# A change to a kernel

A Trainium2 kernel in Tile. Each change is traced through the code before it is run; then its result is given, and at the end why.

## The inputs

From the reference program:

~~~python
kernel_name = 'mk_xattn_seq_d1_seqx_r2_f32fa6'
~~~

The reference program's inputs, by name, type and shape:

~~~text
x: float32 [2, 2048, 640]
ctx_768: float32 [2, 128, 384]
L0_xattn_Wq: float32 [640, 640]
L0_xattn_Wk: float32 [384, 640]
L0_xattn_Wv: float32 [384, 640]
L0_xattn_Wq_ca: float32 [4, 640]
L0_xattn_Wk_ca: float32 [384, 640]
L0_xattn_Wv_ca: float32 [384, 640]
L0_xattn_Wout: float32 [640, 640]
L0_xattn_b_out: float32 [640]
~~~

## The kernel

This version passes the check below. Parts that the changes do not touch are left out, as marked.

~~~python
from contextlib import ExitStack
import concourse.bass as bass
import concourse.tile as tile
from concourse import mybir
from concourse.masks import make_identity
from concourse._compat import with_exitstack
F32 = mybir.dt.float32
F32R = mybir.dt.float32r
AF = mybir.ActivationFunctionType
ALU = mybir.AluOpType
AX = mybir.AxisListType
P = 128
HEADS = 8
T = 4
class Event:
    def __init__(self):
        self.t = None
class Room:
    def __init__(self, n):
        self.at = [0.0] * n
    def when(self, n):
        free = sorted(t for t in self.at if t is not None)
        return free[n - 1] if len(free) >= n else None
    def take(self, n):
        order = sorted((t, i) for i, t in enumerate(self.at) if t is not None)[:n]
# ... lines 26 to 28 left out
class Do:
    def __init__(self, engine, fn, after=None, needs=(), frees=(), marks=(), rank=None, mode=None):
        self.engines = (engine,) if isinstance(engine, str) else engine
        self.fn, self.after, self.needs, self.frees = fn, after, needs, frees
        self.marks, self.rank, self.slots, self.value, self.mode = marks, rank, [], None, mode
class Fork:
# ... lines 35 to 51 stand in the diff
    }
# ... lines 53 to 95 stand in the diff
        while True:
            try:
                op = task.gen.send(value)
            except StopIteration:
                return
            if isinstance(op, Do):
                break
            value = self.begin(op.gen, op.rank)
        op.task, op.at = task, Event()
        op.wait = [task.last] if op.after is None else [self.event(k) for k in op.after]
        op.order = task.rank if op.rank is None else op.rank
        task.last = op.at
        for e in op.engines:
            self.queue[e].append(op)
    def change(self, mode):
        if mode is None or mode == self.mode:
            return 0.0
        return self.LEAVE if self.mode == self.WHOLE else self.SWITCH if mode == self.WHOLE else self.ANOTHER
    def order(self, op):
        return (op.order() if callable(op.order) else op.order) + op.task.more
    def ready(self, op):
        t = 0.0
        for e in op.wait:
            if e.t is None:
                return None
            t = max(t, e.t)
        for room, n in op.needs:
            free = room.when(n)
            if free is None:
# ... lines 125 to 127 left out
    def run(self):
        while any(self.queue.values()):
            best = None
            for e in self.ENGINES:
                found = [(max(r, self.free[e], self.now), op) for op in self.queue[e] if (r := self.ready(op)) is not None]
                if found:
                    t = min(x[0] for x in found)
                    t, op = min(
                        (x for x in found if x[0] <= t + 1e-9),
                        key=lambda x: self.order(x[1]) + self.change(x[1].mode),
                    )
                    if best is None or t < best[0]:
# ... lines 140 to 142 left out
    def issue(self, t, engine, op):
        for e in op.engines:
            self.queue[e].remove(op)
        self.now, self.spent, self.landed, self.engine = t, 0.0, None, engine
# ... lines 147 to 150 left out
        end = t + self.spent + self.TAIL[engine] if self.landed is None else self.landed
        self.log.append((engine, t, t + self.spent, end, op.fn.__qualname__))
        op.at.t = end
# ... lines 154 to 157 left out
        self.go_on(op.task, op)
    def pin(self, ins):
        self.tc.keep_in_program_order(ins)
    def _mode(self, rows, cols):
        mode = tuple(32 if n <= 32 else 64 if n <= 64 else 128 for n in (rows, cols))
        if mode != self.mode or self.idle:
            self.spent += self.START.get(mode, 0.0)
            self.spent += self.DRAIN.get((self.mode, mode), self.DRAINS.get(self.mode, 0.1))
        self.mode, self.idle = mode, False
    def matmul(self, out, lhsT, rhs, **kw):
        rows, cols = lhsT.shape
        wide = rows > 64 and cols > 64
        for c in range(0, cols, 32) if wide else (0,):
            strip = slice(c, c + 32 if wide else cols)
            self.pin(self.nc.tensor.matmul(out[strip], lhsT[:, strip], rhs, **kw))
        n = 1
        for size in rhs.shape[1:]:
            n *= size
        self._mode(rows, 32 if wide else cols)
        at_once = (P // self.mode[0]) * (P // self.mode[1])
        one = lhsT.dtype == F32R
        self.spent += self.slow() * (1 if one else 2) * max(n / 1.2, 107) / 1e3 / at_once * (4 if wide else 1)
# ... lines 180 to 189 left out
    def __getattr__(self, name):
        side, _, what = name.partition("_")
        engine = {"v": self.nc.vector, "a": self.nc.scalar, "g": self.nc.gpsimd}[side]
        base, each = {"v": (0.06, 1.04), "a": (0.13, 0.77), "g": (0.1, 2.1)}[side]
        base += self.MORE.get(name, 0.0)
# ... lines 195 to 210 left out
    def dma(self, out, in_, us, issue=0.45, more=2.8):
        self.pin(self.nc.sync.dma_start(out, in_))
        self.spent += issue
        self.channel = max(self.channel, self.now + self.spent) + us
        self.landed = self.channel + more
# ... lines 216 to 230 left out
):
    nc = tc.nc
    B, S, H = x.shape
# ... lines 234 to 236 left out
    NCH = H // P
    NCC = CAD // P
    NST = S // P
    NSB = S // 512
    HALF = H // 2
# ... lines 242 to 246 left out
    R = D2 - P
    G = 32
    ONE = Y + T
    MAX = 4 * T
    VH = 2 * R
    VR = D - VH
    UNITS = B * NST // 2
    FAST, SPARE, IDLE = 2, 0, 14
    N2 = 3 * G + 2 * B * T
    MB = 4e-6 * P
    desk = Desk(tc)
    matmul, transpose, copy, dma = desk.matmul, desk.transpose, desk.copy, desk.dma
    EITHER = ("ACT", "DVE")
    const = ctx.enter_context(tc.tile_pool(name="const", bufs=1))
    xrow = ctx.enter_context(tc.tile_pool(name="xrow", bufs=1))
    xqp = ctx.enter_context(tc.tile_pool(name="xqp", bufs=1))
    hbm = ctx.enter_context(tc.tile_pool(name="hbm", bufs=1, space=bass.MemoryType.DRAM))
    ps = ctx.enter_context(tc.tile_pool(name="ps", bufs=1, space=bass.MemoryType.PSUM))
    banks, xslots, qslots, rows, staging = Room(4), Room(2), Room(3), Room(0), Room(1)
# ... lines 266 to 268 left out
    eas, es, ebs, pTs, sums = Room(2), Room(2), Room(1), Room(0), Room(0)
# ... lines 270 to 291 left out
    band(quarter, [[-R, 4]], R)
    ones4 = const.tile([P, 4], F32, name="ones4")
    band(ones4, [[-G, 4]], 1, -ONE)
# ... lines 295 to 308 left out
    wq4 = const.tile([P, NCH, P], F32, name="wq4")
    wout_sb = const.tile([P, NCH, H], F32, name="wout_sb")
    wyz = const.tile([P, B, 4, G], F32, name="wyz")
    wyz4 = const.tile([P, B, 4, G], F32, name="wyz4")
# ... lines 313 to 324 left out
    sp = sp_stack.enter_context(tc.tile_pool(name="setup", bufs=1))
# ... lines 326 to 348 left out
        for row in range(0, P, T):
            if row % G < MAX:
                desk.g_dma_start(ca0[row : row + T, :], enc[b, NK:, :])
        desk.landed = desk.now + desk.spent + 3.0
# ... lines 353 to 368 left out
    def first_loads():
# ... lines 370 to 386 left out
        def last():
# ... lines 388 to 410 left out
    def evacuate(dst, src, at=None, **kw):
# ... lines 412 to 423 left out
    def idle_work():
# ... lines 425 to 427 left out
        to, at = op.value
        for n in range(IDLE):
            def product():
# ... lines 431 to 455 left out
    def x_first():
        op = yield Do("NONE", lambda at: wide_rows[at[0]], [], needs=[(first_rows, 1)])
        at, last = op.slots[0][0], op.value[:, : 4 * P].rearrange("p (k s) -> p k s", k=4)
# ... lines 459 to 565 left out
    def y_weights():
        yield Do("NONE", lambda: None, ["caT", ("w", "kca")])
        op = yield Do(
            "PE", lambda at: by_groups(at[0], "p2_kca", cadT, w_c["kca"]),
# ... lines 570 to 578 left out
        wide = sp.tile([P, 2, 4, VR], F32, name="wide")
# ... lines 580 to 617 left out
        pa, at = op.value, op.slots[0]
# ... lines 619 to 649 left out
    def wq_turned():
# ... lines 651 to 671 left out
    def keys():
# ... lines 673 to 677 left out
        for c in (NCH - 1, *range(NCH - 1)):
            def product(s, c=c):
# ... lines 680 to 700 left out
        at = op.slots[0][0]
# ... lines 702 to 720 left out
    def gather_rows():
        STEPS = P * NUM // DEN + 1
# ... lines 723 to 725 left out
        steps = sp.tile([P, NST, STEPS], F32, tag="a2", name="steps")
# ... lines 727 to 742 left out
    def load_wout():
# ... lines 744 to 749 left out
        def last():
# ... lines 751 to 754 left out
    def values_weights():
# ... lines 756 to 758 left out
            "PE", lambda at: by_groups(at[0], "pvca", caT, w_c["vca"]), [("w", "vca"), "caT"],
# ... lines 760 to 766 left out
        yield Do(EITHER, out_of, frees=[(banks, op.slots[0][0])])
# ... lines 768 to 776 left out
        op = yield Do("PE", turned, needs=[(banks, 1)])
# ... lines 778 to 784 left out
        for u in range(2):
            cols = slice(u * HALF, (u + 1) * HALF)
            def product(at, u=u, cols=cols):
                pw = bank(at[0], f"pw2_{u}")[:, :HALF]
                by_blocks("v", (pw, lambda c: wout_sb[:, c, cols], True))
                return pw
            op = yield Do(
                "PE", product, ["blk v"] + [("wout", k) for k in range(3)], needs=[(banks, 1)]
            )
            yield evacuate(
                w2_sb[:N2, cols], op.value[:N2], op.slots[0][0], after=[op.at], marks=[("w2", u)]
            )
    def text_values():
        op = yield load_w("v", Wv, after=[("w", "k")])
# ... lines 799 to 802 left out
        for b in range(B):
            for u in range(2):
                def product(at, b=b, u=u):
# ... lines 806 to 813 left out
                op = yield Do("PE", product, [("w", "v"), "caT"], needs=[(banks, 1)])
# ... lines 815 to 825 left out
                yield Fork(one(Do(
# ... lines 827 to 833 left out
    def open_late():
# ... lines 835 to 841 left out
        yield Do(
            "POOL", go, ["v done", "keys", "query", "wy 1", "wy 0", ("w2", 0), ("w2", 1), "wz"],
# ... lines 844 to 847 left out
    def staged(xi):
        return (
            xi[:, : 4 * 4 * P].rearrange("p (c r a) -> p c r a", c=4, a=R),
            xi[:, 4 * 4 * P :].rearrange("p (r a) -> p r a", a=R),
        )
    def x_load(b, sb, after):
        op = yield Do(
            "SP", lambda at: xrow.tile([P, 4 * H], F32, tag="xz", name=f"xi_{b}_{sb}"), after, needs=[(staging, 1)]
# ... lines 856 to 858 left out
        v = rows_512.rearrange("(r s) (c d) -> s c r d", s=R, c=4)
        w = rows_512.rearrange("(r s) n -> s r n", s=R)
        for i in range(4):
            part = slice(R * i, R * (i + 1))
            d0 = VR + R * i
            yield Do("SP", lambda: dma(most[part], v[:, :, :, d0 : d0 + R], 2.2, 1.3), [])
            def between_pairs():
                if i:
                    dma(rest[part], w[:, :, D2 * i - VR : D2 * i + VR], 0.6, 0.6)
                else:
                    dma(rest[part, :, :VR], w[:, :, H - VR :], 0.6, 0.6)
                    dma(rest[part, :, VR:], w[:, :, :VR], 0.6, 0.6)
            op = yield Do("SP", between_pairs, [])
        landed = op.at
        desk.event(("xi", b, sb)).t = landed.t
# ... lines 874 to 876 left out
        t, at = op.value, op.slots[0][0]
        for k in range(5):
# ... lines 879 to 885 left out
            yield Do(
                "DVE", turn, [landed], frees=[(staging, 0)] if k == 4 else [],
# ... lines 888 to 890 left out
    def queries(n, after, first=False):
        b, sb = divmod(n, NSB)
        yield Do("NONE", lambda: None, after)
        t, at = xt[b, sb]
        def room(s):
            q_of[n] = q_slot(s[0], f"q_{n}"), s[0]
        if first:
            yield Do("NONE", room, after, needs=[(qslots, 1)])
# ... lines 899 to 901 left out
            for i in range(NCH):
                def part(i=i):
# ... lines 904 to 907 left out
                op = yield Do("PE", part, [*after, ("wq", i)])
            for c in range(3):
                yield Fork(one(evacuate(q[:, c, :], pq[c], three[c], after=[op.at], marks=[("qc", n, c)])), 4)
        for c in range(3 if first else 0, NCH):
            def part(s, z=None, c=c):
                if z:
                    room(z)
                pq = bank(s[0], f"pq_{n}_{c}")
                for i in range(2):
                    matmul(pq, wq_of(i, c), t[:, :, i, :], start=(i == 0), stop=False)
                return pq
            own = [(qslots, 1)] if n not in q_of else []
            op = yield Do("PE", part, [*after, "wq4"], needs=[(banks, 1), *own], mode=(P, 32))
            pq, s, q = op.value, op.slots[0][0], q_of[n][0]
            for i0, i1 in ((2, 4), (4, NCH)):
                def part(c=c, i0=i0, i1=i1):
                    for i in range(i0, i1):
                        matmul(pq, wq_of(i, c), t[:, :, i, :], start=False, stop=(i == NCH - 1))
                op = yield Do("PE", part, mode=(P, 32))
            if c < 4:
                yield Fork(one(evacuate(q[:, c, :], pq, s, after=[op.at], marks=[("qc", n, c)], rank=0)), 0)
            else:
                yield Fork(halves_away(n, pq, s, op.at) if n else first_halves(pq, s, op.at), 0)
        used(b, sb, op)
        yield Do("NONE", lambda: None, [("qc", n, c) for c in range(4)], marks=[("q", n)])
    def sums_of_wq():
        quarters = wq_sb[:, :4].rearrange("p (k j) (i m d) -> p k i j m d", k=2, i=2, m=2)[:, :, :, :, :, VR : VR + P]
# ... lines 935 to 938 left out
        halves[1].at.append(desk.now)
# ... lines 940 to 954 left out
    def sums_of_x(n, t):
# ... lines 956 to 959 left out
        for i, x, y, after in (
            (0, b[0][1], b[0][0], []), (1, b[1][1], w[:, 0], [("xs", n, 0)]),
            (2, b[1][1], b[0][1], []), (3, b[1][0], w[:, 1], [("xs", n, 1)]),
        ):
# ... lines 964 to 967 left out
            yield Fork(one(Do(("POOL", "DVE"), less, after, marks=[("xs", n, i)], rank=2)), 2)
        return w, b
    def queries_fast(n, after):
        sb = divmod(n, NSB)
        yield Do("NONE", lambda: None, after + ["late"])
# ... lines 973 to 977 left out
        chains = (
# ... lines 979 to 985 left out
        rank = 10 + 2 * n
        def counted(op, of_sums):
            left["all"] -= 1
            left["sums"] -= of_sums
            if of_sums and not left["sums"]:
                if n + 1 < len(blocks):
                    sums.at[0] = op.at.t
                else:
                    desk.event("last sums").t = op.at.t
            if not left["all"]:
# ... lines 996 to 1002 stand in the diff
                    if z:
                        q_of[n] = q_slot(z[0], f"q_{n}"), z[0]
                    to = bank(s[0], f"pq_{n}_{c}") if s else po
                    for m in range(2):
                        for j in range(2):
                            matmul(
                                to[:, m * 2 * P : (m + 1) * 2 * P], x[:, j, m], y[:, :, j, :],
                                start=(k == 0 and m == 0 and j == 0), stop=(j == 1), skip_group_check=True,
                            )
                    return to
                def fifth(i=i, u=u):
                    for m in range(2):
                        matmul(
                            po[:, m * 2 * P : (m + 1) * 2 * P], wq_of(4, 2 * i + m),
                            t[:, 2 * u : 2 * u + 2, 4, :], start=False, stop=True, skip_group_check=True,
                        )
                if x is not None:
                    needs = ([(banks, 1)] if k == 0 else []) + ([(qslots, 1)] if n not in q_of else [])
                    op = yield Do("PE", product, ready + at, needs=needs, mode=(P, 32))
                    if k == 0:
                        po, s = op.value, op.slots[0][0]
                    if n not in forked:
# ... lines 1025 to 1031 stand in the diff
                yield from read(i, u, po, s, op.at, k == len(steps) - 1)
                at = [desk.event(("qr", n, i, u, len(begun_of[n, i, u]) - 1))]
        def read(i, u, po, s, at, free):
            seen = begun_of.setdefault((n, i, u), [])
            k = len(seen)
            seen.append(at)
            to = q_of[n][0][:, 2 * i : 2 * i + 2, 2 * P * u : 2 * P * (u + 1)]
            src = po.rearrange("p (m t) -> p m t", m=2)
            frees, marks = [(banks, s)] if free else [], [("qr", n, i, u, k)]
            if k == 0:
                yield Fork(one(Do(EITHER, lambda: copy(to, src), [at], frees=frees, marks=marks, rank=0)), 0)
            else:
                yield Fork(one(Do(
# ... lines 1045 to 1051 stand in the diff
            "NONE", lambda: None,
            [("qr", n, i, u, k) for i in range(2) for u in range(2) for k in range(2)],
            marks=[("q", n)],
        )
    begun_of, forked = {}, set()
    def plain(n, t, c, rank, counted):
        def part(s):
            pq = bank(s[0], f"pq_{n}_{c}")
            for i in range(2):
                matmul(pq, wq_of(i, c), t[:, :, i, :], start=(i == 0), stop=False)
            return pq
        op = yield Do("PE", part, needs=[(banks, 1)], mode=(P, 32), rank=rank)
        pq, s = op.value, op.slots[0][0]
        for i0, i1 in ((2, 4), (4, NCH)):
            def part(i0=i0, i1=i1):
                for i in range(i0, i1):
                    matmul(pq, wq_of(i, c), t[:, :, i, :], start=False, stop=(i == NCH - 1))
            op = yield Do("PE", part, mode=(P, 32), rank=rank)
        counted(op, False)
        yield Fork(halves_away(n, pq, s, op.at), 0)
    users = {}
    def used(b, sb, op):
        users[b, sb] = users.get((b, sb), 2) - 1
        if users[b, sb] == 0:
            xslots.at[xt[b, sb][1]] = op.at.t
    def front_rooms():
# ... lines 1078 to 1082 left out
        landing.at.append(desk.now)
        yield Do("NONE", lambda: None, [("rest", 0, i) for i in range(2)])
        t = xrow.tile([P, 2 * P * NCH * 2], F32, tag="xr", name="x_sums")
        sums.tile = t[:, : 16 * P].rearrange("p (n u s q) -> p n u s q", n=4, u=2, s=2)
        half_tiles[0] = t[:, 16 * P :].rearrange("p (e n) -> p e n", e=2).bitcast(F32R)
        sums.at.append(desk.now)
        halves[0].at.append(desk.now)
    rest_tiles, rest_of, away_of, half_tiles = [], {}, {}, [None, None]
    def first_halves(pq, s, at):
# ... lines 1092 to 1097 left out
        yield from halves_away(0, pq, s, op.at, z)
    def halves_away(n, pq, s, at, first=None):
        away = away_of[n] = hbm.tile([P, 2, 512], F32, tag=f"rest_{n}", name=f"away_{n}")
        for k in range(2):
            cols, needs, frees = slice(2 * P * k, 2 * P * (k + 1)), [], []
# ... lines 1103 to 1105 left out
            z = first[:, k] if first is not None else half_tiles[k]
            op = yield Do("ACT", lambda: desk.a_copy(z[:, 0], pq[:, cols]), [at], rank=0)
            op = yield Do(
                "DVE", lambda: desk.v_tensor_tensor(z[:, 1], pq[:, cols], z[:, 0], ALU.subtract), rank=0,
                frees=[(banks, s)] if k else [],
            )
            yield Fork(one(Do(
                "SP", lambda k=k, z=z, cols=cols: dma(away[:, :, cols], z.bitcast(F32), 0.6), [op.at],
                frees=[(halves[k], 0)] if n else [], marks=[("away", 2 * n + k)], rank=0,
            )), 1)
            yield Fork(rest_back(2 * n + k), 1)
    def rest_back(m):
        n, k = divmod(m, 2)
        before = [("rest", m - 1, i) for i in range(2)] if m else []
        op = yield Do("NONE", lambda *i: None, [("away", m)] + before, needs=[(landing, 1)] if m else [])
        t = landing.tile if m else landing.first
        for u in range(2):
            by_rows = away_of[n][VH * u : VH * (u + 1)].rearrange("(g d) i n -> (d i) g n", g=4)
            for e in range(2):
                yield Do(
                    "SP",
                    lambda u=u, e=e, by_rows=by_rows: dma(
                        t[VH * u + G * e : VH * u + G * (e + 1)], by_rows[:, :, 2 * P * k : 2 * P * (k + 1)], 0.7
                    ),
                    [op.at], marks=[("landed", m, u, e)], rank=0,
                )
        for i in range(2):
            op = yield Do(
                "NONE", lambda s: s[0], [("landed", m, u, e) for u in range(2) for e in range(2)], needs=[(rests, 1)]
# ... lines 1135 to 1141 left out
    def yz_block(b, sb):
        yield Do("NONE", lambda: None, [("x", b, sb)])
        t, at = xt[b, sb]
        def product(s, y):
            yz = yz_of[b, sb] = cap.tile([P, 2, 512], F32, tag="yz", name=f"yz_{b}_{sb}")
            pyz = [bank(i, f"pyz_{b}_{sb}_{u}") for u, i in enumerate(s)]
            for h in (0, 1, 4, 3, 2, 7, 6, 5):
                (u, g), half = place[h], slice(VH * (h % 2), VH * (h % 2 + 1))
                matmul(
# ... lines 1151 to 1162 stand in the diff
        )
        pyz, s, yz = op.value, op.slots[0], yz_of[b, sb]
        used(b, sb, op)
        for u in range(2):
            yield Do(
                "ACT", lambda u=u: desk.a_activation(yz[:, u, :], pyz[u], AF.Identity, bias=ones),
                [op.at], frees=[(banks, s[u])], marks=[("yz", b, sb, u)],
            )
        yield Fork(y_rows(b, sb), 9)
# ... lines 1172 to 1174 left out
        for u in range(2):
            def move(z, u=u):
                zs = cap.tile([P, 512], F32, tag=f"zs{z[0]}", name=f"zs_{b}_{sb}_{u}")
                desk.v_stream_shuffle(
                    zs, yz[:, u, :], [Y + t for t in range(T)] * 4 + [ONE] * 2 + [G - 1] * 14
# ... lines 1180 to 1205 left out
    def zop_tile(b, sb, after):
        op = yield Do(
            "NONE", lambda z: cap.tile([P, 2, 512], F32R, tag=f"zop{z[0]}", name=f"zop_{b}_{sb}"),
            after, needs=[(zops, 1)], rank=0,
# ... lines 1210 to 1213 left out
    def y_rows(b, sb):
        yz = yz_of[b, sb]
        kept = hbm.tile([P, 4, 2, 4 * G], F32, tag=f"y_{b}_{sb}", name=f"y_{b}_{sb}")
# ... lines 1217 to 1228 left out
        both = [("y out", b, sb, u) for u in range(2)]
# ... lines 1230 to 1235 left out
        for a in range(4):
            def back(a=a):
                dma(
                    y_sb[R * a : R * (a + 1), sb].rearrange("p g u s k -> p g (u s k)"),
# ... lines 1240 to 1242 left out
    def adapter(b):
        op = yield Do("POOL", lambda: load_ca(b), [("cop", b - 1)] if b else [])
        yield Do(
            "ACT", lambda: desk.a_copy(cop[:, 0, :], ca0), [op.at] + ([("s2 half", b - 1, 0)] if b else [])
# ... lines 1247 to 1256 left out
        last = c_at
        for sb in range(NSB):
            for ct in range(NCC):
                for u in range(2):
                    def scores(s, sb=sb, ct=ct, u=u):
                        q4 = late_sq.tile([P, 4, 512], F32, tag="sq", name=f"s1_{b}_{sb}_{ct}_{u}")
                        for g in range(4):
                            part = slice(G * g, G * (g + 1))
                            matmul(
                                q4[:, g, :], cop[part, 0, ct * P : (ct + 1) * P],
                                zop_of[b, sb][part, u, :], start=True, stop=True,
                            )
                        return q4
                    op = yield Do("PE", scores, [("zop", b, sb, u), c_at], needs=[(quad, 1)])
# ... lines 1271 to 1276 left out
        both, at = op.value, op.slots[0][0]
# ... lines 1278 to 1287 left out
        for j in range(2):
# ... lines 1289 to 1293 left out
            op2 = yield Do("PE", turn, [op.at], needs=[(banks, 1)])
# ... lines 1295 to 1300 left out
        if b + 1 < B:
            yield Fork(adapter(b + 1), 0)
        for j in range(2):
# ... lines 1304 to 1306 left out
            for v in range(PIECES):
                def scores(s, e, j=j, v=v):
                    q4 = late_sq.tile([P, 4, 512], F32, tag="sq", name=f"s2_{b}_{j}_{v}")
                    for st, c, at in pieces(v):
                        for g in range(4):
                            part = slice(G * g, G * (g + 1))
# ... lines 1313 to 1333 left out
        found, at = [], 512 * v
# ... lines 1335 to 1340 left out
    def contract(b, j, acc, at):
        for v in range(PIECES):
            def part(v=v):
# ... lines 1344 to 1376 left out
    def second(b):
# ... lines 1378 to 1425 left out
        for ct in range(NCC):
            op = yield Do("NONE", lambda e: ea_tile(e[0], f"o2_{b}_{ct}"), [here], needs=[(eas, 1)])
            o2, k = op.value.rearrange("p g k -> p (g k)")[:, :H], op.slots[0][0]
            for u in range(2):
                cols = slice(u * HALF, (u + 1) * HALF)
                def product(s, u=u, cols=cols):
# ... lines 1432 to 1451 left out
        if b == B - 1:
            def more():
# ... lines 1454 to 1464 left out
    def text_scores(m):
        n = m // 2
        for k, (b, st) in enumerate(tiles(m)):
            def product(s, e, st=st, b=b, k=k):
                q = q_of[n][0]
                part = slice(st % 4 * P, (st % 4 + 1) * P)
                sc = [bank(i, f"sc_{b}_{st}_{u}") for u, i in enumerate(s)]
                for j in range(4):
                    for u in range(2):
                        half = slice(VH * u, VH * (u + 1))
# ... lines 1475 to 1478 left out
                for j in range(4):
                    for u in range(2):
                        half = slice(VH * u, VH * (u + 1))
# ... lines 1482 to 1486 left out
            op = yield Do(
                "PE", product, [("q", n), "keys", ("rest", m, k)], needs=[(banks, 2), (es, 1)], marks=[("sc", m, k)],
                mode=(64, P),
# ... lines 1490 to 1495 left out
    def softmax(m, k, sc, s, i, at):
# ... lines 1497 to 1542 left out
    def probabilities(m):
# ... lines 1544 to 1561 left out
    def wide(kind, i, name):
# ... lines 1563 to 1565 left out
        return late["pool"].tile([P, 4, 2, HEADS, R], F32, tag=kind, name=name)
    def take_rows():
        def more(*z):
            row_of.extend(four_rows(xrow.tile([P, 4, H], F32, tag="xz", name="x_more")))
            rows.at += [desk.now] * 4
        yield Do("NONE", more, [("x", B - 1, NSB - 1)], needs=[(staging, 1)])
        yield Do("NONE", lambda: None, ["last sums"] + [("away", 2 * n) for n in range(len(blocks))])
        row_of.extend(four_rows(xrow.tile([P, 4, H], F32, tag="xr", name="last_rows")))
        rows.at += [desk.now] * 4
    def take_pT():
        op = yield Do("NONE", lambda z: z[0], [("x", B - 1, NSB - 1)], needs=[(xslots, 1)])
        spare["pT"] = op.value
        pTs.at.append(op.at.t)
        yield Do("NONE", lambda: None, ["last query"] + [("away", 2 * n + 1) for n in range(len(blocks))])
        pTs.at.append(desk.now)
    def take_hs():
        yield Do("NONE", lambda: None, ["last query"])
        def in_x(z):
            t = slot(z[0], "hs_0", [P, 10, 2 * P])
            hs_sets.append((t[:, :8], t[:, 8]))
        op = yield Do("NONE", in_x, needs=[(xslots, 1)])
        hss.at.append(op.at.t)
        for i in range(2):
            def in_q(z, i=i):
                t = q_slot(z[0], f"hs_{i + 1}")
                hs_sets.append((t.rearrange("p c (x n) -> p (c x) n", x=2), fifths[i]))
            op = yield Do("NONE", in_q, ["wsum"], needs=[(qslots, 1)])
            hss.at.append(op.at.t)
    fifths = []
    def sums_of_wout():
        yield Do("NONE", lambda: None, ["last query"])
# ... lines 1597 to 1601 left out
        for i, x, y, after in (
            (0, w[0][1], w[0][0], []), (2, w[1][1], w[0][1], []), (1, w[1][1], t[:, 0], [("wsum", 0)]),
            (3, w[1][0], t[:, 1], [("wsum", 1)]),
        ):
            def less(i=i, x=x, y=y):
                (desk.g_tensor_tensor if desk.engine == "POOL" else desk.v_tensor_tensor)(t[:, i], x, y, ALU.subtract)
            yield Fork(one(Do(("DVE", "POOL"), less, after or ["last query"], rank=0, marks=[("wsum", i)])), 0)
        yield Do("NONE", lambda: None, [("wsum", i) for i in range(4)], marks=["wsum"])
    def residual(m):
        xr = xr_of[m] = []
        for b, st in tiles(m):
# ... lines 1613 to 1616 left out
            op = yield Do("SP", load, [("back", m)], needs=[(rows, 1)])
            xr.append((op.value, op.slots[0][0], op.at))
# ... lines 1619 to 1625 left out
    def add_second(t, b, st):
# ... lines 1627 to 1632 left out
        desk.landed = desk.now + desk.spent + 6.5
# ... lines 1634 to 1636 left out
        rank = lambda: 30 + m if desk.known(("o2", b)) else 60 + m
        yield from text_out_fast(m, rank)
    def hidden(m, c0, n, ph):
# ... lines 1640 to 1642 left out
        for k in range(n):
            for h in (2 * (c0 + k), 2 * (c0 + k) + 1) if c0 < 4 else ():
                for i in range(2):
                    part = slice(VH * (h % 2) + R * i, VH * (h % 2) + R * (i + 1))
                    matmul(
                        ph[part, k * N : (k + 1) * N], vpad[b][:, h, R * i : R * (i + 1)],
                        pT[:, :, :, h, :].rearrange("p i k a -> p k i a"),
                        start=True, stop=True, skip_group_check=True,
                    )
        for h in (0, 2, 4, 6, 1, 3, 5, 7) if c0 == 4 else ():
            part = slice(R * (h // 2), R * (h // 2 + 1))
            matmul(
                ph[part, :N], vpad[b][:, h, VH:],
                pT[:, :, :, h, :].rearrange("p i k a -> p k i a"),
                start=(h % 2 == 0), stop=(h % 2 == 1), skip_group_check=True,
            )
        return ph
    def text_out_fast(m, rank):
        N = 2 * P
        hs, at_hs = None, None
        for c0, n in ((0, 2), (2, 2), (4, 1)):
            def product(s, z=None, c0=c0, n=n):
# ... lines 1665 to 1667 left out
            op = yield Do(
                "PE", product, [("pT", m), "v done"], needs=[(banks, 1)] + ([(hss, 1)] if c0 == 0 else []),
                frees=[(pTs, room_of["pT", m])] if c0 == 4 else [],
                mode=(P, 32), rank=rank,
            )
            (hs, fifth), at_hs = fast_of[m]
            to = hs[:, c0 : c0 + n].rearrange("p c t -> p (c t)") if c0 < 4 else fifth
            def out_of(ph=op.value, to=to, n=n):
                copy(to, ph[:, : n * N])
            yield Fork(one(Do(
# ... lines 1678 to 1680 left out
        last = [fifth[:, i * P : (i + 1) * P] for i in range(2)]
# ... lines 1682 to 1684 left out
        for name, to, x, y, op, after in (
# ... lines 1686 to 1688 left out
        ):
            def sums(to=to, x=x, y=y, op=op):
                (desk.g_tensor_tensor if desk.engine == "POOL" else desk.v_tensor_tensor)(to, x, y, op)
            yield Fork(one(Do(("DVE", "POOL"), sums, after, marks=[("hs", m, name)], rank=1)), 1)
# ... lines 1693 to 1698 left out
        ready = [("xr", m)]
        chains = (
            (((a[0][0], w[0][0], None), one_h, ((0, 0),)), ((s2, t2, None), [("hs", m, "s2")], ((1, 0),)),
             ((s1, t1, None), [("hs", m, "s1")], ((0, 1),)), ((None, None, (1, 1)), end_h, ((1, 1),))),
            (((s3, t3, None), [("hs", m, "s3")], ((1, 1),)), ((a[1][1], t4, (1, 0)), both_h + end_h, ((1, 0),))),
# ... lines 1704 to 1710 stand in the diff
                    to = bank(s[0], f"po_{m}_{n}") if s else po
                    pairs = [(x[:, c], y[:, c]) for c in range(2)] if x is not None else []
                    if plus:
                        pairs.append((last[plus[0]], five[plus[1]]))
                    for c, (l, r) in enumerate(pairs):
                        matmul(
                            to[:, :HALF], l, r, start=(k == 0 and c == 0), stop=(c == len(pairs) - 1),
                            skip_group_check=True,
                        )
                    return to
                op = yield Do(
                    "PE", product, after + at + ready, needs=[(banks, 1)] if k == 0 else [], mode=(P, 32), rank=rank
                )
                if k == 0:
                    po, s = op.value, op.slots[0][0]
                end = k == len(steps) - 1
                if end:
                    left["products"] -= 1
                    if not left["products"]:
                        hss.at[at_hs] = op.at.t
                def add(i=i, u=u, po=po):
                    t = xr_of[m][i][0][:, u * HALF : (u + 1) * HALF]
                    desk.v_tensor_tensor(t, t, po[:, :HALF], ALU.add)
                op = yield Do("DVE", add, [op.at], frees=[(banks, s)] if end else [], rank=1)
                at = [op.at]
                tile_left[m, i] = tile_left.get((m, i), 4) - 1
                ends.setdefault((m, i), []).append(op.at)
# ... lines 1738 to 1744 stand in the diff
        cols = slice(u * HALF, (u + 1) * HALF)
        def go():
            t = xr_of[m][k][0]
            desk.v_tensor_tensor(t[:, cols], t[:, cols], po[:, :HALF], ALU.add)
        op = yield Do(
            "DVE", go, [at, ("xr", m)], frees=[(banks, s)], marks=[("added", m, k, u)], rank=1
        )
        if u:
            yield from stored(m, k, [("added", m, k, 0), op.at])
    def stored(m, k, both):
# ... lines 1755 to 1757 left out
        own = []
        if gather_last[m] and not desk.known(("o2", b)):
            part = hbm.tile([P, H], F32, tag=f"early_{m}_{k}", name=f"early_{b}_{st}")
            op = yield Do("SP", lambda: dma(part, t, 1.3), both, frees=[(rows, i)])
            yield Do("NONE", lambda: None, [op.at, ("o2", b)])
            def load(at, _):
                t = row_of[at[0]]
                dma(t, part, 1.3)
                return t
            op = yield Do("SP", load, needs=[(rows, 1), (ending, 1)], rank=-1)
            t, i, own = op.value, op.slots[0][0], [(ending, op.slots[1][0])]
# ... lines 1769 to 1772 left out
        yield Do("SP", lambda: dma(rows_out, t, 1.3), both, frees=[(rows, i)] + own)
    blocks = [(b, sb) for b in range(B) for sb in range(NSB)]
    def text(m):
        yield Fork(residual(m), 30 + m - 0.5)
        yield Fork(text_scores(m), lambda: m if not any(t is not None for t in qslots.at) else 10 + m)
        yield Fork(probabilities(m), 30 + m)
# ... lines 1779 to 1786 left out
    begin(queries(0, [("x", 0, 0)], True), 4)
    begin(wq_turned(), 2)
    begin(y_weights(), 2)
    begin(keys(), 6)
    begin(gather_rows(), 8)
    begin(load_wout(), 3)
    begin(values_weights(), 7)
    begin(text_values(), 7)
    begin(open_late(), 0)
    for n, (b, sb) in enumerate(blocks):
        if n:
            after = [("x", *blocks[n - 1])] + ([("q", n - NSB + 1)] if n >= NSB else [])
            begin(x_load(b, sb, after), 2 + 0.1 * n)
        begin(yz_block(b, sb), -1)
        if n:
            begin((queries if n < FAST else queries_fast)(n, [("x", b, sb)]), 10 + 2 * n)
    begin(adapter(0), 0)
    for m in range(UNITS):
        begin(text(m), 30 + m)
    begin(sums_of_wq(), 1)
# ... lines 1807 to 1814 left out
def kernel(**inputs):
# ... lines 1816 to 1822 left out
    for name in _INS:
        a = _np.ascontiguousarray(inputs[name])
        arrays[f"in_{name}_dram"] = a
        args.append(nc.dram_tensor(f"in_{name}_dram", a.shape, _mybir.dt.from_np(a.dtype), kind="ExternalInput").ap())
    for i, (shape, dtype) in enumerate(_OUTS):
        dt = _mybir.dt.from_np(_np.dtype(dtype))
        args.append(nc.dram_tensor(f"out_{i}_dram", shape, dt, kind="ExternalOutput").ap())
# ... lines 1830 to 1832 left out
    got = tuple(r.results[0][f"out_{i}_dram"] for i in range(len(_OUTS)))
    return got[0]
~~~

## The check

Each version is built for the chip and then run in the instruction-level simulator with its race detector on. The run must end, and the outputs must be finite and agree with the reference within bounds. A version can fail by a data race, a semaphore race, a deadlock, NaN or inf, wrong values, a read of memory that it has not written, or a refusal by the build. The simulator fills memory that was never written with NaN and refuses most reads of bytes that still belong to an earlier tile. Tile gives a tile its slot at its first write; tiles of one tag take their slots in the order in which the code first writes them, while other ready work may be reordered; a deadlock over slots is found when the kernel is built.

## Change 1, to the kernel above

~~~diff
--- before.py
+++ after.py
@@ -35,17 +35,17 @@
     def __init__(self, gen, rank):
         self.gen, self.rank = gen, rank
 class Task:
-    def __init__(self, gen, rank, key, more):
-        self.gen, self.rank, self.key, self.more, self.last = gen, rank, key, more, Event()
+    def __init__(self, gen, rank, more):
+        self.gen, self.rank, self.more, self.last = gen, rank, more, Event()
 class Desk:
     ENGINES = ("PE", "ACT", "DVE", "POOL", "SP", "NONE")
     WHOLE, SWITCH, LEAVE, ANOTHER = (P, 32), 12.6, 12.9, -0.8
-    START = {(P, P): 0.107, (64, P): 0.143, (P, 64): 0.107, (64, 32): 0.1, (P, 32): 0.03}
+    START = {(P, P): 0.06, (64, P): 0.107, (P, 64): 0.107, (64, 32): 0.03, (P, 32): 0.03}
     DRAIN = {
-        ((P, P), (32, P)): 0.136, ((P, P), (64, P)): 0.035, ((P, P), (P, 64)): 0.056, ((P, P), (P, 32)): 0.067,
-        ((32, P), (P, 32)): 0.049, ((P, 64), (P, P)): 0.07, ((P, P), (P, P)): 0.0,
+        ((P, P), (32, P)): 0.136, ((P, P), (64, P)): 0.095, ((P, P), (P, 32)): 0.093,
+        ((32, P), (P, 32)): 0.06, ((P, P), (P, P)): 0.0,
     }
-    DRAINS = {(64, P): 0.172, (32, P): 0.108, (P, 32): 0.115}
+    DRAINS = {(64, P): 0.148, (32, P): 0.108, (P, 32): 0.1}
     MORE = {
         "v_transpose": 0.025, "v_stream_shuffle": 0.09, "v_scalar_tensor_tensor": 0.07, "v_reciprocal": 0.035,
         "a_activation": 0.045,
@@ -53,43 +53,49 @@
     COLD = 5.2
     TAIL = {"PE": 0.25, "DVE": 0.18, "ACT": 0.2, "POOL": 0.25, "SP": 0.1, "NONE": 0.0}
     RANKS = {
-        "adapter": {1: 0.3},
-        "chain": {8: -11, 9: -18, 12: -2, 13: -1, 14: -17, 15: -5, 17: 4, 18: 4, 19: 8, 20: -6, 24: -15, 26: 6,
-            27: 2, 37: -13, 38: 14, 39: 14, 40: 14, 41: 3, 45: 6, 50: 12, 51: 10, 52: -5, 57: -2, 62: 2, 65: -8,
-            67: 0.1, 68: 0.1, 69: 0.1, 71: 11, 80: -12, 85: 9},
-        "contract": {0: 4, 3: 8},
-        "halves_away": {1: -6, 6: 7},
-        "keys": {0: 4},
-        "probabilities": {3: 7, 4: 1, 8: -4, 10: 4, 14: -0.5},
-        "queries": {0: -2},
-        "queries_fast": {4: 1},
-        "residual": {14: -14},
-        "rest_back": {8: 4, 9: 12, 10: -11},
-        "second": {0: 1.6},
-        "softmax": {12: -6, 19: 4, 21: 1, 22: 3, 23: -3, 24: 2, 26: -7, 27: -10, 28: 10},
-        "stored": {7: -8},
-        "sums_of_wq": {0: 4},
-        "text_scores": {0: -2, 5: -2},
-        "text_values": {0: 13},
-        "values_weights": {0: 6},
-        "wq_turned": {0: 2},
-        "x_load": {1: -12, 6: -6},
-        "y_rows": {1: 5, 3: 10, 4: 10, 7: 10},
-        "yz_block": {0: -11, 1: -6, 5: 1.3, 6: 5, 7: 4.7},
+        "adapter": {(1,): 0.3},
+        "chain": {(4, 0): -11, (4, 1): -18, (5, 0): -2, (5, 1): -1, (5, 2): -17, (5, 3): -5, (6, 1): 4, (6, 2): 4,
+            (6, 3): 8, (7, 0): -6},
+        "contract": {(0, 0): 4, (1, 1): 8},
+        "halves_away": {(2,): -6, (7,): 7},
+        "keys": {(): 4},
+        "probabilities": {(3,): 7, (4,): 1, (8,): -4, (10,): 4, (14,): -0.5},
+        "queries": {(0,): -2},
+        "queries_fast": {(6,): 1},
+        "residual": {(14,): -14},
+        "rest_back": {(8,): 4, (9,): 12, (10,): -11},
+        "second": {(0,): 1.6},
+        "softmax": {(6, 0): -6, (9, 1): 4, (10, 1): 1, (11, 0): 3, (11, 1): -3, (12, 0): 2, (13, 0): -7, (13, 1): -10,
+            (14, 0): 10},
+        "stored": {(5, 0): -8},
+        "sums_chain": {(0, 0): -15, (0, 2): 6, (0, 3): 2, (3, 1): -2, (4, 0): 14, (4, 1): 3, (5, 1): -13, (5, 2): 14,
+            (5, 3): 14, (6, 1): 6, (7, 2): 12, (7, 3): 10, (8, 0): -5, (9, 2): 2, (10, 0): -12, (11, 1): -8,
+            (11, 3): 0.1, (12, 0): 0.1, (12, 1): 0.1, (12, 3): 11, (15, 1): 9},
+        "sums_of_wq": {(): 4},
+        "text_scores": {(0,): -2, (5,): -2},
+        "text_values": {(): 13},
+        "values_weights": {(): 6},
+        "wq_turned": {(): 2},
+        "x_load": {(0, 2): -12, (1, 3): -6},
+        "y_rows": {(0, 1): 5, (0, 3): 10, (1, 0): 10, (1, 2): 10},
+        "yz_block": {(0, 0): -11, (0, 1): -6, (1, 1): 1.3, (1, 2): 5, (1, 3): 4.7},
     }
     def __init__(self, tc):
         self.tc, self.nc, self.now, self.spent, self.mode = tc, tc.nc, 0.0, 0.0, None
         self.free = {e: 0.0 for e in self.ENGINES}
         self.queue = {e: [] for e in self.ENGINES}
-        self.events, self.landed, self.channel, self.log, self.begun = {}, 0.0, 0.0, [], {}
+        self.events, self.landed, self.channel, self.log = {}, 0.0, 0.0, []
     def event(self, key):
         return key if isinstance(key, Event) else self.events.setdefault(key, Event())
     def known(self, key):
         return self.event(key).t is not None
     def begin(self, gen, rank):
-        name = gen.__name__
-        n = self.begun[name] = self.begun.get(name, -1) + 1
-        task = Task(gen, rank, (name, n), self.RANKS.get(name, {}).get(n, 0.0))
+        frame, key = gen.gi_frame, []
+        for arg in frame.f_code.co_varnames[: frame.f_code.co_argcount]:
+            if type(frame.f_locals[arg]) is not int:
+                break
+            key.append(frame.f_locals[arg])
+        task = Task(gen, rank, self.RANKS.get(gen.__name__, {}).get(tuple(key), 0.0))
         task.last.t = self.now
         self.go_on(task, None)
     def go_on(self, task, value):
@@ -996,7 +1002,7 @@
                 used(*sb, op)
                 if n + 1 == len(blocks):
                     desk.event("last query").t = op.at.t
-        def chain(c, steps):
+        def chain(n, c, steps):
             po, s, at = None, None, []
             for k, ((x, y, plus), ready, (i, u)) in enumerate(steps):
                 def product(s=None, z=None, k=k, x=x, y=y):
@@ -1025,7 +1031,7 @@
                         forked.add(n)
                         desk.event(("q slot", n)).t = desk.now
                         for c2 in (1, 2, 3):
-                            yield Fork(chain(c2, chains[c2]), rank + 0.1 * c2)
+                            yield Fork(chain(n, c2, chains[c2]), rank + 0.1 * c2)
                 if plus:
                     op = yield Do("PE", fifth, [op.at] + at, mode=(P, 32))
                 counted(op, any(key[0] == "xs" for key in ready))
@@ -1045,7 +1051,7 @@
                     "DVE", lambda: desk.v_tensor_tensor(to, to, src, ALU.add), [at, ("qr", n, i, u, 0)],
                     frees=frees, marks=marks, rank=0,
                 )), 0)
-        yield Fork(chain(0, chains[0]), rank)
+        yield Fork(chain(n, 0, chains[0]), rank)
         yield Do("NONE", lambda: None, [("q slot", n)])
         yield from plain(n, t, NCH - 1, rank - 0.5, counted)
         yield Do(
@@ -1151,12 +1157,13 @@
                     pyz[u][G * g : G * (g + 1), :], wyz[half, b, h // 2, :], t[half, :, h // 2, :],
                     start=True, stop=False, skip_group_check=True,
                 )
-            for u in range(2):
-                half = slice(2 * R * u, 2 * R * (u + 1))
-                matmul(
-                    pyz[u], wyz4[half, b, :, :].rearrange("p g k -> p (g k)"), t[half, :, 4, :],
-                    start=False, stop=True, skip_group_check=True,
-                )
+            for g in range(4):
+                for u in range(2):
+                    half = slice(2 * R * u, 2 * R * (u + 1))
+                    matmul(
+                        pyz[u][G * g : G * (g + 1), :], wyz4[half, b, g, :], t[half, :, 4, :],
+                        start=False, stop=True, skip_group_check=True,
+                    )
             return pyz
         op = yield Do(
             "PE", product, [("x", b, sb), "wy 0", "wy 1", "wz"], needs=[(banks, 2), (yzs, 1)],
@@ -1704,7 +1711,7 @@
             (((a[0][1], w[1][0], (0, 0)), both_h + end_h, ((0, 0),)),),
             (((s4, w[1][1], (0, 1)), [("hs", m, "s4")] + end_h, ((0, 1),)),),
         )
-        def chain(n, steps):
+        def sums_chain(m, n, steps):
             po, s, at = None, None, []
             for k, ((x, y, plus), after, ((i, u),)) in enumerate(steps):
                 def product(s=None, k=k, x=x, y=y, plus=plus):
@@ -1738,7 +1745,7 @@
                 if not tile_left[m, i]:
                     yield Fork(stored(m, i, ends[m, i]), 1)
         for n, steps in enumerate(chains):
-            yield Fork(chain(n, steps), 30 + m)
+            yield Fork(sums_chain(m, n, steps), 30 + m)
     fast_of, tile_left, ends = {}, {}, {}
     def added(m, k, u, po, s, at):
         b, st = tiles(m)[k]
~~~

### Trace

1. The diff, hunk by hunk.
- Hunk 1: `Task` loses `key`; the cost tables `START`, `DRAIN`, `DRAINS` get new numbers. No buffer is touched.
- Hunk 2: `RANKS` is keyed by tuples, with a new entry `sums_chain`; `self.begun` goes; `begin` builds its key from the generator's leading int arguments.
- Hunks 3 to 5: `chain(c, steps)` becomes `chain(n, c, steps)`, with both call sites changed.
- Hunk 6: in `yz_block` the closing matmul over all of `pyz[u]` becomes four matmuls, each into `pyz[u][G*g : G*(g+1)]` with `wyz4[half, b, g, :]`. It touches two PSUM banks taken by `needs=[(banks, 2), ...]`.
- Hunks 7 and 8: the second `chain` is renamed `sums_chain(m, n, steps)`, with its call site.

2. Does dropping `Task.key` or `begun` break the Python? `begin` calls `Task(gen, rank, more)` with three arguments, as the new constructor takes. The printed uses of a task are `gen`, `last`, `rank` and `more`. The log line uses `op.fn.__qualname__`. Lines 147 to 150, 154 to 157 and 1807 to 1814 are left out, so any use of `key` there is unseen.

3. The new `begin`. The generator has not started, so `gi_frame.f_locals` holds its arguments, those captured by inner closures included. `chain(4, 0, steps)` gives the key (4, 0) and stops at the tuple `steps`. `keys()` gives (). `queries(0, [...], True)` gives (0,), stopping at the list. A missing key yields 0.0. The value only enters `order`, which chooses among ops that `ready` has already admitted, so `after` and `needs` still gate every op.

4. Shadowing. In `chain(n, ...)` the parameter equals the enclosing `n`: both calls pass `n`. The nested `product` and `fifth` see the same number; `read` and `counted` use the outer one. In `sums_chain`, `m` is passed through unchanged, and the recursion-free call `Fork(sums_chain(m, n, steps), 30 + m)` matches the signature.

5. Do new costs and ranks alter which instruction orders are legal? They change the order of tracing, and `pin` keeps that order. Slots are handed out by `Room`s, released through `frees` or by setting `at` directly after the reader is issued. Tile derives its semaphores from the trace, so a reorder that respects `after` and `needs` stays synchronised. A dependency held only by modelled time would be exposed here; none is visible in the printed lines. The removed `DRAIN` keys fall to `self.DRAINS.get(self.mode, 0.1)`. The new mode (64, 32) has a `START` entry.

6. Shapes in hunk 6. `R = D2 - P`; `rows_512.rearrange("(r s) ...", s=R)` with four parts `R*i` filling 128 partitions gives R = 32, so `VH` = 64 and `2*R` = 64. Before: `lhsT` [64, 128], `wide` false since rows is not above 64, one matmul per u into 128 partitions. After: `lhsT` = `wyz4[half, b, g, :]` is [64, 32], and the output has 32 partitions and 512 columns. Column block g of the old `(g k)` view is exactly `wyz4[half, b, g, :]`, so the sums are equal. First trip g=0, u=0: rows 0 to 63, bank s[0], partitions 0 to 31. Middle g=1, u=1: rows 64 to 127, bank s[1], partitions 32 to 63. Last g=3, u=1: rows 64 to 127, bank s[1], partitions 96 to 127. Row starts 0 and 64 and column starts 0, 32, 64, 96 are the positions that the Trainium skill, "TensorE: Matmul & The Clock Gate", allows, and `lhsT` and `t[half, ...]` start at the same partition. The same `wyz4` bytes are read as before, under the same `after` list.

7. Written-bits. Each of the eight `start=True` matmuls clears one bank on one quadrant and sets the bits of its 512 columns. Assuming `place` covers all eight pairs (u, g), which the old whole-bank accumulate needed for right values, each new matmul adds onto its own quadrant. No `start=True` comes between. Accumulation is unchanged.

8. Neighbours on TensorE. The Trainium skill, "PSUM — Partial Sum Buffer", states that different row tiles of one tiling mode must not write one bank and quadrant at once, and that different quadrants of one bank run clean. Among the new matmuls, u=0 always uses rows 0 to 63 into bank s[0], and u=1 rows 64 to 127 into bank s[1]; the two row tiles alternate but never share a bank.

9. The question that remains is the first loop against the new one. Before, the closing matmuls ran in mode (64, 128) and the first loop in (64, 32), so a change of tiling mode separated them. Now all sixteen are 64 by 32. Quadrant (u, g) is first written by head h from row tile `h % 2`, then by the new matmul from row tile u. If `place[h]` has u different from `h % 2` for some head, two row tiles of one mode write the same bank and quadrant, and Tile gives two TensorE instructions queue order only. The definition of `place` is left out.

10. What the printed order shows about `place`. Heads run 0, 1, 4, 3, 2, 7, 6, 5, whose parities are 0, 1, 0, 1, 0, 1, 0, 1: the row tile alternates on every matmul. The closing loop ties bank u to row half u. With u = `h % 2`, four even heads fill the four quadrants of bank s[0] from rows 0 to 63 and four odd heads fill bank s[1] from rows 64 to 127, and consecutive matmuls alternate banks, as the new loop does. The counts fit: four heads of each parity, four quadrants a bank. With any other placement the passing first loop would itself put two row tiles of one mode into one bank back to back. This supports u = `h % 2` without proving it. Under it each bank is written by one row tile throughout, and the same page says matmuls start and complete in program order, so the add follows the first write.

11. Readers and waits. `a_activation(yz[:, u, :], pyz[u], ...)` reads the whole bank after `[op.at]`; Tile now makes it depend on four closing writers instead of one. No wait was removed. No SBUF or PSUM allocation grows.

12. Weighing. No fault is certain from the printed lines. The renames are neutral, the tables reorder admitted work, and the split matmul computes the same sums. The riskiest new access is the `start=False` write into `pyz[u][G * g : G * (g + 1), :]`, now in the same tiling mode as the first loop; `half = slice(2 * R * u, 2 * R * (u + 1))` keeps one row tile to a bank among the new matmuls, and the alternating head order points to the same pairing in the first loop. A bank conflict through the unseen `place` is the chief remaining risk, a slot deadlock from the new order the second. The forecast is a pass.

Verdict before the run: it passes the check (chance of passing: 80 in 100).

### Result

The version failed with a data race.

~~~text
PsumBankConflict: PSUM bank conflict (core 0): PE WRITE(pyz_0_0_0_661) and the earlier PE WRITE(pyz_0_0_0_661) both use PSUM bank 2, partitions 32-63, and nothing orders them: the earlier instruction is PE instruction #282 and engine PE is only synchronized with PE instructions through #268. PSUM collision: two Tensor Engine matmuls from different row tiles (stationary operands at SBUF partitions 64 and 0, tiling mode 64x32) write the same PSUM bank quadrant (partitions 32-63 and 32-63) without ordering. The PE array runs different row tiles of one tiling mode concurrently; on trn2 this is NRT error 1004 (PSUM_COLLISION) at 4 or more fp32 columns per matmul and silently wrong sums at 1-2 columns.
Prior Instruction I-664 :  PE Matmult out=[dt.float32@pyz_0_0_0_661_set+16384:[[512, 32], [1, 512]]] in=[dt.float32@xt_0_0_166_set+163840:[[2560, 64], [640, 4], [1, 128]], dt.float32@wyz_101_set+16384:[[256, 64], [1, 32]]] start_tensor_calc=True stop_tensor_calc=False tile_size=(64, 32) tile_position=(64, 32) 
Current Instruction I-673 :  PE Matmult wait:S[DVE_49]>=63 out=[dt.float32@pyz_0_0_0_661_set+16384:[[512, 32], [1, 512]]] in=[dt.float32@xt_0_0_166_set+512:[[2560, 64], [640, 4], [1, 128]], dt.float32@wyz4_102_set+32:[[256, 64], [1, 32]]] start_tensor_calc=False stop_tensor_calc=True tile_size=(64, 32) tile_position=(0, 32) 
~~~

## Trying a fix

Step 9 found this: I-664 is head 1, row tile 64, in `pyz[0]` partitions 32-63; I-673 is the closing g=1, u=0 from row tile 0. Both run 64x32, so nothing orders them. A repair must restore a mode change; 64-column closings keep a split.

~~~diff
--- before.py
+++ after.py
@@ -1158,9 +1158,10 @@
                     start=True, stop=False, skip_group_check=True,
                 )
-            for g in range(4):
+            for g in (0, 2):
                 for u in range(2):
                     half = slice(2 * R * u, 2 * R * (u + 1))
                     matmul(
-                        pyz[u][G * g : G * (g + 1), :], wyz4[half, b, g, :], t[half, :, 4, :],
+                        pyz[u][G * g : G * (g + 2), :],
+                        wyz4[half, b, g : g + 2, :].rearrange("p g k -> p (g k)"), t[half, :, 4, :],
                         start=False, stop=True, skip_group_check=True,
                     )
~~~

The closing products become 64x64, so a change of tiling mode again separates them from the 64x32 head products, as 64x128 did in the passing kernel. Each bank receives closing products from one row tile only, and the two column pairs cover all 128 partitions once. Sums and space are unchanged. The risks are a checker that does not count this particular mode change, and a later fault under the new ranks, since the run stopped early. A pass is likelier. Chance of passing: 79 in 100.

The patched version passed the check.

The run confirms that closing products in 64x64 pass where 64x32 ones collided, though not on a chip. The patch cures the fault and gives up the four-way split and the one tiling mode for all of `product`; the change's other hunks stay. "A repair must restore a mode change" is too strong: a wait between the two writes, or separate banks added afterwards, would also serve. The printed lines show no second place to mend.

## Why change 1 failed

The rule is in the message and in the Trainium skill, "PSUM — Partial Sum Buffer": different row tiles of one tiling mode must not write one bank and quadrant unsynchronised.

The first loop also stands in the passing kernel. There the closing matmul has 128 columns, another tiling mode, so the rule's condition is not met. The same page reports error 1004 on a chip at 4 or more fp32 columns, and these write 512; whether these two overlap in time on a chip was not run.

The trace in hindsight. Step 9 posed the right question; step 10 closed it wrongly: "With any other placement the passing first loop would itself put two row tiles of one mode into one bank back to back." Those writes go to different quadrants, and the rule in the message is by bank and quadrant, so the first loop's passing says nothing about `place`. The clean runs on different quadrants that step 8 cites are, on that page, pairs of two different engines, not of two row tiles. The pairing u = `h % 2` was assumed.

`x_load` pointed otherwise, and the message settles it: `place[1]` has u = 0. `rest[part]` takes `w[:, :, D2 * i - VR : D2 * i + VR]`, straddling an odd and an even head, and for i=0 the two ends of the row. Chunk 4, rows 0 to 63, then likely holds heads 7, 0, 1, 2, so bank u mixes parities.

Step 10's appeal to program order was made under that pairing; it does not exclude overlap between row tiles. In step 12 the quoted `half` line covers only the new matmuls against each other, and its claim that the head order "points to the same pairing in the first loop" repeats the error of step 10; it was right to name a bank conflict through the unseen `place` as the chief risk. The slot deadlock it feared did not appear, and the patched version ran to the end without one.

To carry over. When matmuls of one tiling mode write the same PSUM bank, as after a split that gives a matmul the tile size of earlier ones, list for each quadrant the row start of every writer. If two differ and no wait that covers the earlier write, and no explicit drain, lies between them, expect a bank conflict.
